# A change to a kernel

A Trainium2 kernel in raw Bass. Each change is traced through the code before it is run; then its result is given, and at the end why.

## The inputs

From the reference program:

~~~python
kernel_name = 'mk_adaln_ffn_d1_seqx_r4_66b874'
~~~

The reference program's inputs, by name, type and shape:

~~~text
x: float32 [4, 512, 512]
cond_2048: float32 [4, 512]
L0_cond_W_emb: float32 [512, 1024]
L0_cond_b_emb: float32 [1024]
L0_cond_g_norm: float32 [512]
L0_cond_W_qkv: float32 [512, 1536]
L0_cond_g_q: float32 [32]
L0_cond_g_k: float32 [32]
L0_cond_W_out: float32 [512, 512]
L0_ffn_ln1_w: float32 [512]
L0_ffn_ln2_w: float32 [512]
L0_ffn_kv_d_w: float32 [512, 128]
L0_ffn_q_d_w: float32 [512, 128]
L0_ffn_k_u_w: float32 [128, 256]
L0_ffn_v_u_w: float32 [128, 512]
L0_ffn_q_u_w: float32 [128, 256]
L0_ffn_rope_k_w: float32 [512, 256]
L0_ffn_rope_q_w: float32 [128, 256]
L0_ffn_o_w: float32 [512, 512]
L0_ffn_sh_gate: float32 [512, 256]
L0_ffn_sh_up: float32 [512, 256]
L0_ffn_sh_down: float32 [256, 512]
L0_ffn_r_gate: float32 [7, 512, 256]
L0_ffn_r_up: float32 [7, 512, 256]
L0_ffn_r_down: float32 [7, 256, 512]
L0_ffn_router_w: float32 [512, 7]
L0_ffn_router_b: float32 [7]
~~~

## The kernel

This version passes the check below. Parts that the changes do not touch are left out, as marked.

~~~python
from contextlib import ExitStack
import math
import numpy as np
import concourse.bass as bass
from concourse import mybir
F32 = mybir.dt.float32
F32R = mybir.dt.float32r
I32 = mybir.dt.int32
ALU = mybir.AluOpType
ACT = mybir.ActivationFunctionType
AX = mybir.AxisListType
P = 128
B, S, D = 4, 512, 512
NT, NC = S // P, D // P
H, DH = 16, 32
# ... lines 16 to 18 left out
NE, NR = 8, 7
NI = INNER // P
HPG, NG = P // DH, H * DH // P
SCALE = float(DH) ** -0.5
SCALING = 8.0
# ... lines 24 to 31 left out
OW = HALF + VW
# ... lines 33 to 52 left out
def beside_heads(k):
    i, j, after, at = k - 1, k + 1, k + 2, {}
# ... lines 55 to 70 left out
    if k == 0:
        square, norm, scale = normalize(j)
# ... lines 73 to 95 left out
    if after < NB:
        square, norm, scale = normalize(after)
# ... lines 98 to 144 left out
NSHARED = B * NT
NROUTED = (2 * B * S - NR) // P + NR
NTILES = NSHARED + NROUTED
ROUTED = range(NSHARED, NTILES)
SPARE = P
# ... lines 150 to 156 stand in the diff
    def __init__(self, name, sem, banks, no=None):
        self.banks, self.n, self.no = banks, len(banks), no
# ... lines 159 to 178 left out
def build(nc, x_d, cond_d, wemb_d, bemb_d, gnorm_d, wqkv_d, gq_d, gk_d, wout_d, ln1_d, ln2_d, kvd_d,
          qd_d, ku_d, vu_d, qu_d, rk_d, rq_d, ow_d, gate_d, up_d, down_d, rw_d, rb_d, cos_d, sin_d,
          out_d):
    dram = lambda name, shape: nc.dram_tensor(name, shape, F32, kind="Internal").ap()
    x1_s = dram("x1_s", (B, P, NT, D))
    acc_s = dram("acc_s", (B * S + SPARE, D))
    acc2_s = dram("acc2_s", (B * S + SPARE, D))
    x2_s = dram("x2_s", (B * S + SPARE, D))
    by_batch = lambda t: t[0:B * S].rearrange("(b t p) n -> b p t n", t=NT, p=P)
    split_s = dram("split_s", (NG, P, 4, S))
    with ExitStack() as ctx:
        sem = lambda name: ctx.enter_context(nc.semaphore(name))
        psum = ctx.enter_context(nc.psum_tensor("psum", [P, 8, 512], F32))
        at = lambda name, where, shape, dt=F32: nc.alloc_sbuf_tensor_at(name, shape, dt, offset=where)
# ... lines 193 to 201 left out
        ones, below = small("ones", [P, P]), small("below", [P, P])
        vcol = small("vcol", [P, 38])
        logits = small("logits", [P, B * NT, NE])
# ... lines 205 to 216 left out
        w_of = small("weight_of_slot", [P, NROUTED])
        expert_of = small("expert_of_tile", [P, NROUTED], I32)
# ... lines 219 to 228 left out
        yb = tiles("tile_y", [P, 2, D])
# ... lines 230 to 251 left out
        oh, ol = rest("o_hi", [P, NC, S], F32R), rest("o_lo", [P, NC, S], F32R)
# ... lines 253 to 263 left out
        es_raw = at("shared_raw", WEIGHTS_AT + 4 * (NC + NI) * 512, [P, NC + NI, 512])
        erh, erl = last_("routed_hi", [P, NR, NC + NI, 512], F32R), last_("routed_lo", [P, NR, NC + NI, 512], F32R)
        ew_size = 4 * (NC + NI) * 512
        er_lo_at = last_.where - NR * ew_size
# ... lines 268 to 279 stand in the diff
        count_i, tiles_i = work("count_int", [P, NE], I32), work("tiles_int", [P, NE], I32)
        ends = [work(f"tile_ends{i}", [P, 8 + NE]) for i in range(3)]
        slot = work("slot", [P, 2, B * NT])
        slot_i, part_i = work("slot_int", [P, 2, B * NT], I32), work("part_int", [P, 2, 2, B * NT], I32)
        part = work("part", [P, 2, 2, B * NT])
        upto, tok1 = work("upto", [P, P]), work("token_plus_1", [P, B * NT])
        ef, rf, rtmp = work("expert_f", [P, NROUTED]), work("row_f", [P, NROUTED]), work("row_tmp", [P, NROUTED])
# ... lines 287 to 294 left out
        spare_set = sem("spare_rows_set")
# ... lines 296 to 312 left out
        r_ld, acc_ok, acc_st, x2_st = sem("residuals_loaded"), sem("acc_ready"), sem("acc_stored"), sem("x2_rows_stored")
        lg_ok = sem("logits_ready")
        ring = Ring("ring", sem, (0, 1), RING_NO)
        sq = Ring("scores", sem, (2, 3, 6))
        sk = Ring("scoresT", sem, (4, 5))
        o = Ring("pv", sem, (7,))
# ... lines 319 to 325 stand in the diff
        h_mm, h_hi, h_lo = (sem(f"tile_{x}") for x in ("h_turned", "h_hi", "h_lo"))
# ... lines 327 to 343 stand in the diff
        W2_D, W2_KU, W2_Q, W2_VU = 0, 2048, 2304, 2816
        W2_CUT = [(n * 512, 512) for n in range(6)] + [(3072, 256)]
# ... lines 346 to 349 left out
        def _(sp):
# ... lines 351 to 405 left out
            def store_x2(i):
                sp.wait_ge(h_n, NT * (i - B + 1))
                sp.dma_start(by_batch(x2_s)[i - B], res[:, :, :]).then_inc(x2_st, 16)
# ... lines 409 to 411 left out
            for row, src in ((32, gq_d), (33, gk_d)):
                sp.dma_start(vrow[row:row + 1, :].rearrange("a (h d) -> a h d", d=DH),
                             src.rearrange("(a d) -> a d", a=1).unsqueeze(1).broadcast_to([1, HPG, DH])).then_inc(v_ld, 16)
# ... lines 415 to 421 left out
            sp.dma_start(rope[:, 1], sin_d.rearrange("(t p) r -> p t r", p=P)).then_inc(v2_ld, 16)
            sp.dma_start(rwt[:, :, 0:NR], rw_d.rearrange("(c p) e -> p c e", p=P)).then_inc(v2_ld, 16)
# ... lines 424 to 434 stand in the diff
                for a in range(2):
                    load_pair(0, 2 * g + a)
            load_x(1)
            place_rows(0)
            for k in range(NB):
                i, j = k - 1, k + 1
                for m in range(STEPS_H):
                    if max_turn(k * STEPS_H + m) is not None:
                        place_rows(max_turn(k * STEPS_H + m))
                    for key in BESIDE[k].get(m - 2, ()):
                        if key[0] == "turn":
                            {"k": store_k, "q": store_q}[key[3]](*key[1:3])
                    for next_, q in loads_at(m):
                        if k + next_ < NB and (k or m):
# ... lines 449 to 456 stand in the diff
                        store_x1(i)
                    if i >= 0 and phase(i) == 2 and m == 46:
# ... lines 459 to 461 left out
                    if k == B - 2 and m == 46:
# ... lines 463 to 467 left out
                        for to, width, src in ((W2_KU, 256, ku_d), (W2_Q, 256, qu_d), (W2_Q + 256, 256, rq_d),
                                               (W2_VU, 512, vu_d)):
                            sp.dma_start(w2_raw[:, to:to + width], src).then_inc(w2_ld, 16)
                    if k == B and m == 54:
                        ring.wait_full(sp, ("out", B - 1, NT - 1))
                        sp.dma_start(o2_raw[:, :, :], ow_d.rearrange("(c p) n -> p c n", p=P)).then_inc(o2_ld, 16)
                        sp.dma_start(ln2row[:, :], ln2_d.rearrange("(a n) -> a n", a=1).broadcast_to([P, D])).then_inc(o2_ld, 16)
                    if k == NB - 1 and m == 38:
                        ring.wait_full(sp, ("v", LAST, NT - 1))
                        for to, src in ((0, gate_d), (INNER, up_d)):
                            sp.dma_start(es_raw[:, 0:NC, to:to + INNER],
# ... lines 479 to 481 left out
            def load_rows(i):
# ... lines 483 to 495 stand in the diff
                                 src[1 + e].rearrange("(c p) i -> p c i", p=P)).then_inc(er_ld[e], 16)
                sp.dma_start(ew_raw[e][:, NC:, :], down_d[1 + e].rearrange("(c p) i -> p c i", p=P)).then_inc(er_ld[e], 16)
# ... lines 498 to 510 stand in the diff
            store_acc(LAST)
            load_expert(2)
            store_x2(LAST)
            for s in range(NSHARED):
                if s + 4 < NSHARED:
# ... lines 516 to 525 stand in the diff
                    load_expert(4)
                if s == 3:
                    sp.wait_ge(lg_ok, B)
                    load_expert(5)
                if s == 4:
                    load_expert(6)
            last2 = max(r for r in range(NROUTED) if to_second(r))
            sp.wait_ge(y_added[1], 16 * (last2 // 2 + 1))
            sp.wait_ge(y_mm, NSHARED)
            for b in range(B - 1):
                sp.dma_start(sum2[:, b], by_batch(acc2_s)[b]).then_inc(sum2_ld, 16)
            sp.wait_ge(y_mm, NTILES)
            sp.dma_start(sum2[:, B - 1], by_batch(acc2_s)[B - 1]).then_inc(sum2_ld, 16)
            for q in range(2):
                sp.wait_ge(y_added[q], 16 * (NROUTED // 2))
            for b in range(B):
                sp.dma_start(sum1[:, b], by_batch(acc_s)[b]).then_inc(sum_ld[b], 16)
# ... lines 543 to 547 left out
        def _(pe):
            def three(out, lhs, rhs):
                n = len(lhs)
                for i, ((ah, al), (bh, bl)) in enumerate(zip(lhs, rhs)):
                    nc.tensor.matmul(out, ah, bh, start=(i == 0), stop=False)
                    nc.tensor.matmul(out, al, bh, start=False, stop=False)
                    last = nc.tensor.matmul(out, ah, bl, start=False, stop=(i == n - 1))
                return last
            def turn(key, src):
                ring.wait_free(pe, key)
                for t in range(NT):
                    last = nc.tensor.transpose(psum[:, ring.bank(key), t * P:(t + 1) * P], src(t), ident[:, :])
# ... lines 560 to 578 left out
            def beside(key):
# ... lines 580 to 624 left out
                elif kind == "back":
# ... lines 626 to 628 left out
                    for t in range(NT):
                        last = nc.tensor.transpose(psum[:, ring.bank(key), t * P:t * P + OW],
# ... lines 631 to 658 left out
                elif kind == "router":
                    if at_[0] == 0:
# ... lines 661 to 665 left out
                        last = three(psum[0:NE, ring.bank(key), :], [(rwh[:, c, :], rwl[:, c, :]) for c in range(NC)], chans())
                    else:
                        ring.wait_read(pe, ("router", j, 0))
                        ring.wait_free(pe, key)
                        for t in range(NT):
                            last = nc.tensor.transpose(psum[:, ring.bank(key), t * NE:(t + 1) * NE],
                                                       junk[0:NE, t * P:(t + 1) * P], ident[0:NE, 0:NE])
                    ring.filled(last, key)
            def scores(M):
# ... lines 675 to 682 left out
                last = nc.tensor.matmul(psum[:, bank, 0:n], st[:, 0, t * P:(t + 1) * P], st[:, 1, 0:n],
                                        start=True, stop=not causal)
                if causal:
                    last = nc.tensor.matmul(psum[:, bank, t * P:n], mask[:, :], identr[:, :], start=False, stop=True)
# ... lines 687 to 693 left out
            def scores_t(M):
# ... lines 695 to 703 left out
                last = nc.tensor.matmul(psum[:, bank, lo:S], st[:, 1, t * P:(t + 1) * P], st[:, 0, lo:S],
                                        start=True, stop=not causal)
                if causal:
                    last = nc.tensor.matmul(psum[:, bank, lo:lo + P], identr[:, :], mask[:, :], start=False, stop=True)
# ... lines 708 to 725 left out
            for m in range(2 * NC):
                for c in range(NC):
                    last = nc.tensor.matmul(psum[:, 3, m * B:(m + 1) * B], wemb[:, c, m * P:(m + 1) * P],
# ... lines 729 to 752 left out
            def tile_turn(i):
# ... lines 754 to 761 left out
                for c in range(NC):
                    last = nc.tensor.transpose(psum[:, XB[i % 2], c * P:(c + 1) * P], xg[:, i % 2, c * P:(c + 1) * P],
                                               ident[:, :])
                last.then_inc(t_mm, 1)
            expert = {}
            def weight(i, n, c):
                if i not in ROUTED:
                    return (esh, esl)[n][:, c, :]
                return (erh, erl)[n][:, bass.ds(expert[i], 1), c, :].rearrange("p a n -> p (a n)")
            def gate_up(i, half):
                q = i % 2
                if half == 0:
# ... lines 774 to 785 stand in the diff
                    else:
                        sq.wait_read(pe, NSTEPS - 2 + i)
                for c in (2 * half, 2 * half + 1):
# ... lines 789 to 791 left out
                    last = nc.tensor.matmul(out, xth[:, q, c, :], weight(i, 1, c), start=False, stop=(c == NC - 1))
                if half == 1:
                    last.then_inc(g_mm, 1)
            def turn_h(i):
# ... lines 796 to 801 left out
                for n in range(NI):
                    last = nc.tensor.transpose(psum[:, HB, (q * NI + n) * P:(q * NI + n + 1) * P],
                                               hv[:, q, n * P:(n + 1) * P], ident[:, :])
                last.then_inc(h_mm, 1)
            def down(i):
                q = i % 2
                pe.wait_ge(h_lo, i + 1)
                if i:
                    pe.wait_ge(y_out, i)
                else:
                    o.wait_read(pe, NB * NPR - 1)
                for n in range(NI):
                    out = psum[:, YB, :]
                    nc.tensor.matmul(out, hth[:, q, n, :], weight(i, 0, NC + n), start=(n == 0), stop=False)
# ... lines 816 to 837 stand in the diff
            gate_up(0, 0)
# ... lines 839 to 842 left out
            for s in range(NTILES):
# ... lines 844 to 848 left out
                if s == X2_SLOT:
                    beside(("x2", LAST, 0))
# ... lines 851 to 859 stand in the diff
                    beside(("x2", LAST, 3))
                if s == ROUTER_SLOT:
                    beside(("router", LAST, 1))
        @block.scalar
        def _(act):
# ... lines 865 to 875 left out
            def beside(key):
# ... lines 877 to 934 left out
                        hi_of(key, split[:, {"q": 0, "k": 2}[c], :])
# ... lines 936 to 942 stand in the diff
            def max_rows(p):
# ... lines 944 to 1001 left out
            def split_expert(e, c):
# ... lines 1003 to 1009 stand in the diff
                                     ACT.Copy).then_inc(er_hi, 1)
            def hi_of_x(i):
# ... lines 1012 to 1014 left out
                nc.scalar.activation(xth[:, i % 2].rearrange("p c t -> p (c t)"), psum[:, XB[i % 2], :],
                                     ACT.Copy).then_inc(x_hi, 1)
# ... lines 1017 to 1021 left out
            def hi_of_h(i):
                act.wait_ge(h_mm, i + 1)
                if i >= 2:
                    act.wait_ge(y_mm, i - 1)
# ... lines 1026 to 1031 stand in the diff
            silu(0)
# ... lines 1033 to 1041 stand in the diff
                if s == X2_SLOT:
                    beside(("x2", LAST, 0))
                    beside(("x2", LAST, 1))
                if s + 1 < NTILES:
                    silu(s + 1)
# ... lines 1047 to 1055 stand in the diff
            nc.gpsimd.memset(vs[:, :, 0:P], 0.0).then_inc(c_ok, 1)
            nc.gpsimd.memset(ones[:, :], 1.0).then_inc(c_ok, 1)
            nc.gpsimd.memset(below[:, :], 1.0).then_inc(c_ok, 1)
# ... lines 1059 to 1065 left out
            nc.gpsimd.memset(oh[:, 0, :].bitcast(F32), 0.0).then_inc(c_ok, 1)
            pool.wait_ge(c_ok, CONSTANTS)
            def lo_of_value(key, hi, out):
                n = VALUE_NO[key]
                pool.wait_ge(v_hi, n + 1)
                nc.gpsimd.tensor_tensor(out, vs[:, n % 2, :], hi.bitcast(F32), ALU.subtract).then_inc(v_lo, 1)
# ... lines 1072 to 1142 left out
            def split_expert(e, c):
                pool.wait_ge(er_hi, 3 * EXPERT_ORDER.index(e) + c + 1)
                nc.gpsimd.tensor_tensor(erl[:, e, 2 * c:2 * c + 2, :], ew_raw[e][:, 2 * c:2 * c + 2, :],
                                        erh[:, e, 2 * c:2 * c + 2, :].bitcast(F32), ALU.subtract).then_inc(er_lo, 1)
            def gather(i):
                r = ROUTED.index(i)
                pool.wait_ge(t_mm, i - 1)
                nc.gpsimd.indirect_dma_start(xg[:, i % 2, :], None, x2_s[:, :],
                                             bass.IndirectOffsetOnAxis(ap=row_of[:, r:r + 1], axis=0))\
                    .then_inc(xg_got[i % 2], 16)
            def scatter(i):
                r = ROUTED.index(i)
                pool.wait_ge(y_out, i + 1)
                if r == 0:
                    for q in range(2):
                        pool.wait_ge(y_st[q], 16 * (NSHARED // 2))
                if r >= 2:
                    pool.wait_ge(y_added[r % 2], 16 * (r // 2))
                if r % 2 and not to_second(r):
                    pool.wait_ge(y_added[0], 16 * (r // 2 + 1))
# ... lines 1163 to 1195 stand in the diff
                    gather(s + 4)
                scatter(s)
        @block.vector
        def _(dve):
# ... lines 1200 to 1237 left out
            def beside(key):
# ... lines 1239 to 1277 left out
                elif kind == "rope":
# ... lines 1279 to 1289 left out
                    wide = lambda a, w: a.unsqueeze(1).broadcast_to([P, H, w])
# ... lines 1291 to 1304 left out
                elif kind == "back":
# ... lines 1306 to 1310 left out
                    to = oc[:, p // 2 % 2, :, p % 2 * 2 * DH:(p % 2 + 1) * 2 * DH].rearrange("p t (a d) -> p t a d", d=DH)
# ... lines 1312 to 1329 left out
                elif kind == "scale2":
# ... lines 1331 to 1335 left out
                    V.scalar_tensor_tensor(out=res[:, t, :], in0=res[:, t, :], scalar=rst2[:, 0, t:t + 1], in1=ln2row[:, :],
                                           op0=ALU.mult, op1=ALU.mult).then_inc(h_n, 1)
                elif kind == "upto":
                    ring.wait_full(dve, key)
                    bank = ring.bank(key)
                    glink(V.tensor_copy(upto[:, :], psum[:, bank, 0:P]))
                    glink(V.tensor_scalar(tok1[:, :], upto[:, 0:B * NT], float(P), 1.0, ALU.mult, ALU.add))
# ... lines 1343 to 1348 stand in the diff
                    for t_ in ends:
                        glink(V.memset(t_[:, 0:8], 0.0))
                    assert glink.n == STEP_CONST
                elif kind == "router":
# ... lines 1353 to 1355 left out
                    else:
                        V.tensor_tensor(logits[:, (j - B) * NT:(j - B + 1) * NT, :],
                                        psum[:, ring.bank(key), 0:NT * NE].rearrange("p (t e) -> p t e", e=NE),
                                        rb[:, :].unsqueeze(1).broadcast_to([P, NT, NE]), ALU.add).then_inc(lg_ok, 1)
                        dve.wait_ge(lg_ok, j - B + 1)
                        dve.sem_inc(ring.free[RING_NO[key] % 2], 1)
# ... lines 1362 to 1398 left out
            for M in range(NSTEPS):
                if M + LEAD < NSTEPS:
                    maximum(M + LEAD)
                if M < NSTEPS:
                    k, m = divmod(M, STEPS_H)
                    for key in BESIDE[k].get(m, ()):
                        if key[0] == "w2":
                            n = key[1]
                            if n < NC:
                                dve.wait_ge(w2_ld, 7 * 16)
                                w = w2_raw[:, n * 512:(n + 1) * 512]
                                V.tensor_scalar(w, w, vcol[:, 28 + n:29 + n], None, ALU.mult).then_inc(w2_sc, 1)
                        elif key[0] not in ("wo1", "wo2", "ws"):
                            beside(key)
            def lo_of_x(i):
                dve.wait_ge(x_hi, i + 1)
                V.tensor_tensor(xtl[:, i % 2].rearrange("p c t -> p (c t)"), psum[:, XB[i % 2], :],
                                xth[:, i % 2].rearrange("p c t -> p (c t)").bitcast(F32), ALU.subtract).then_inc(x_lo, 1)
            def hidden(i):
# ... lines 1418 to 1421 left out
                V.tensor_tensor(hv[:, q, :], psum[:, GB[q], INNER:], sg[:, q, :], ALU.mult).then_inc(h_v, 1)
            def lo_of_h(i):
                q = i % 2
                dve.wait_ge(h_hi, i + 1)
# ... lines 1426 to 1444 stand in the diff
                glink(V.tensor_tensor(ti, pr, over_last(best[:, k, :], NR), ALU.is_equal))
                glink(V.scalar_tensor_tensor(out=ti, in0=over_tokens(upto[:, 0:NR], NR), scalar=-float(NR), in1=ti,
                                            op0=ALU.add, op1=ALU.mult))
                glink(V.tensor_reduce(low[:, :], ti, AX.X, ALU.min))
                glink(V.scalar_tensor_tensor(out=top[:, k, :, 0:NR], in0=over_tokens(upto[:, 0:NR], NR), scalar=-float(NR),
                                            in1=over_last(low[:, :], NR), op0=ALU.add, op1=ALU.is_equal))
            def choose_first():
                dve.wait_ge(g_exp, 1)
# ... lines 1453 to 1458 left out
            def choose_second():
# ... lines 1460 to 1462 left out
                for d in (1, 2, 4, 8):
                    src, at_ = counts[at_], 2 if at_ == 1 else 1
                    glink(V.tensor_tensor(counts[at_][:, 8:, :], src[:, 8:, :], src[:, 8 - d:8 - d + B * NT, :], ALU.add))
                assert glink.n == STEP_COUNTED
            def weigh_and_place():
                glink(V.tensor_tensor(wsum[:, 0, :], best[:, 0, :], best[:, 1, :], ALU.add))
                glink(V.reciprocal(wsum[:, 1, :], wsum[:, 0, :]))
# ... lines 1470 to 1475 stand in the diff
                glink(V.tensor_scalar(tiles_i[:, :], count_i[:, :], 7, None, ALU.logical_shift_right))
                glink(V.tensor_copy(ends[0][:, 8:], tiles_i[:, :]))
                at_ = 0
                for d in (1, 2, 4):
                    src, at_ = ends[at_], 2 if at_ == 1 else 1
# ... lines 1481 to 1512 stand in the diff
                tok = psum[:, 1, 0:NROUTED]
# ... lines 1514 to 1521 stand in the diff
                                erh[:, e, 2 * c:2 * c + 2, :].bitcast(F32), ALU.subtract).then_inc(er_lo2, 1)
# ... lines 1523 to 1531 left out
            for s in range(NTILES):
# ... lines 1533 to 1541 left out
                if s == ROUTER_SLOT:
                    beside(("router", LAST, 0))
                if s + 1 < NTILES:
                    hidden(s + 1)
# ... lines 1546 to 1552 stand in the diff
                if s == ROUTER_SLOT:
                    beside(("router", LAST, 1))
                if s == CHOOSE_SLOT:
                    choose_first()
                if s == CHOOSE_SLOT + 1:
                    choose_second()
# ... lines 1559 to 1577 stand in the diff
            for b in range(B):
                dve.wait_ge(sum_ld[b], 16)
                for t in range(NT):
                    V.tensor_tensor(sum1[:, b, t, :], sum1[:, b, t, :], sum2[:, b, t, :], ALU.add).then_inc(summed, 1)
# ... lines 1582 to 1610 left out
~~~

## The check

Each version is built for the chip and then run in the instruction-level simulator with its race detector on. The run must end, and the outputs must be finite and agree with the reference within bounds. A version can fail by a data race, a semaphore race, a deadlock, NaN or inf, wrong values, a read of memory that it has not written, or a refusal by the build. The simulator fills memory that was never written with NaN and refuses most reads of bytes that still belong to an earlier tile. The race detector takes semaphore waits and drains, with what follows from them, as order. Queue order serves between TensorE's matmuls and transposes, except in the row-tile case below; on another engine it does not order a compute instruction's write after an earlier compute instruction's read, whatever the distance. It also counts as data races, when nothing orders them, two engines on one PSUM bank and 32-partition quadrant, reads included; two matmuls from different row tiles of one tiling mode into one bank and quadrant; and two Pool instructions in which different Q7 cores both read or both write the same 16 partitions, the cores being counted from each operand's start partition. A wait on an engine's compute instruction covers its earlier compute instructions. Most reads of SBUF or PSUM bytes last written under another tensor's name are refused, padding included.

## Change 1, to the kernel above

~~~diff
--- before.py
+++ after.py
@@ -150,7 +150,9 @@
 def to_second(r):
     return r % 2 and r < NROUTED - 1
 EXPERT_ORDER = (1, 3, 2, 4, 5, 6, 0)
-BY_POOL, BY_DVE = EXPERT_ORDER[:5], EXPERT_ORDER[5:]
+BY_DVE = ((6, 2), (0, 0), (0, 1), (0, 2))
+BY_POOL = [(e, c) for e in EXPERT_ORDER for c in range(3) if (e, c) not in BY_DVE]
+PAY = 3
 SMALL_AT, TILES_AT, TILES_SIZE = 1152, 8160, 24576
 WEIGHTS_AT, SBUF_END = TILES_AT + TILES_SIZE, 229344
 class Ring:
@@ -268,12 +270,15 @@
         ew_raw = [at(f"expert{e}_raw", er_lo_at + e * ew_size, [P, NC + NI, 512]) for e in range(NR)]
         assert rest.where <= last_.where <= SBUF_END
         work = Strip(last_.where - ew_size * 2 * NR)
-        onehot = at("row_onehot", work.where, [P, 2, NT, P])
+        onehot = at("row_onehot", work.where, [P, 2, NT, P], F32R)
+        passed = at("tile_ends_passed", work.where, [P, NROUTED, NR - 1])
         top = work("top", [P, 2, B * NT, NE])
         prob, tied = work("router_probs", [P, B * NT, NE]), work("router_ties", [P, B * NT, NE])
         slot_e = work("slot_by_expert", [P, B * NT, NE])
         counts = [work(f"counts{i}", [P, 8 + B * NT, NE]) for i in range(3)]
-        hit, load = work("tile_hit", [P, NT, NROUTED]), work("tile_payload", [P, 2, NT, 2, NROUTED])
+        work.where -= 4 * (8 + B * NT) * NE
+        hit, load = work("tile_hit", [P, NT, NROUTED]), work("tile_payload", [P, 2, NT, PAY, NROUTED], F32R)
+        payload = work("payload", [P, 2, B * NT, PAY])
         spare1 = work("spare_plus_1", [P, 1])
         best, low = work("best", [P, 2, B * NT]), work("lowest", [P, B * NT])
         wsum, wtop = work("wsum", [P, 2, B * NT]), work("wtop", [P, 2, B * NT])
@@ -319,7 +324,7 @@
         es_ld, es_hi, es_lo = (sem(f"shared_{x}") for x in ("loaded", "hi", "lo"))
         er_ld = [sem(f"expert{e}_loaded") for e in range(NR)]
         er_hi, er_lo, er_lo2 = (sem(f"expert_{x}") for x in ("hi", "lo_by_pool", "lo_by_dve"))
-        xg_ld, acc_ld, y_st = ([sem(f"tile_{x}{i}") for i in range(2)] for x in ("rows_loaded", "acc_loaded", "stored"))
+        xg_ld, y_st = ([sem(f"tile_{x}{i}") for i in range(2)] for x in ("rows_loaded", "stored"))
         xg_got, y_added = ([sem(f"tile_{x}{i}") for i in range(2)] for x in ("rows_gathered", "added"))
         t_mm, x_hi, x_lo = (sem(f"tile_{x}") for x in ("turned", "x_hi", "x_lo"))
         g_mm, g_silu, h_v = (sem(f"tile_{x}") for x in ("gate_up", "silu", "h"))
@@ -327,17 +332,21 @@
         y_mm, y_out = sem("tile_down"), sem("tile_y")
         g_exp, g_step, g_mm_r = sem("router_exp"), sem("router_steps"), sem("router_products")
         routed, out_st = sem("slots_ready"), sem("output_stored")
+        experts_known = sem("expert_of_tile_ready")
         sum2_ld, sum_ld = sem("second_sums_loaded"), [sem(f"sums_loaded{b}") for b in range(B)]
         summed = sem("sums_added")
         XB, GB, HB, YB = (4, 5), (2, 3), 6, 7
-        X2_SLOT, ROUTER_SLOT, CHOOSE_SLOT, COUNT_SLOT, TABLE_SLOT, READ_SLOT = 1, 2, 3, 5, 7, 11
-        STEP_CONST, STEP_FIRST, STEP_COUNTED, STEP_SLOTS, STEP_EXPERTS, STEP_CHUNK = 10, 18, 28, 38, 53, 8
-        HI_SLOT = ((0, 1, 0), (0, 1, 1), (1, 1, 2), (2, 3, 0), (2, 3, 1), (3, 3, 2), (3, 2, 0), (4, 2, 1), (4, 2, 2),
-                   (5, 4, 0), (5, 4, 1), (6, 4, 2), (6, 5, 0), (7, 5, 1), (7, 5, 2), (8, 6, 0), (8, 6, 1), (9, 6, 2),
-                   (12, 0, 0), (12, 0, 1), (13, 0, 2))
+        X2_SLOT, ROUTER_SLOT, CHOOSE_SLOT, COUNT_SLOT, READ_SLOT = 1, 2, 3, 5, 12
+        STEP_CONST, STEP_FIRST, STEP_COUNTED, STEP_PLACED, STEP_SLOTS, STEP_CHUNK = 11, 19, 29, 41, 47, 3
+        HI_SLOT = ((0, 1, 0), (0, 1, 1), (0, 1, 2), (1, 3, 0), (2, 3, 1), (3, 3, 2), (4, 2, 0), (4, 2, 1), (5, 2, 2),
+                   (5, 4, 0), (6, 4, 1), (6, 4, 2), (7, 5, 0), (7, 5, 1), (8, 5, 2), (8, 6, 0), (9, 6, 1), (9, 6, 2),
+                   (13, 0, 0), (13, 0, 1), (13, 0, 2))
+        POOL_SLOT = {(1, 2): 1, (3, 0): 2, (3, 1): 2, (3, 2): 3, (2, 0): 4, (2, 1): 5, (2, 2): 6, (4, 0): 7, (4, 1): 8,
+                     (4, 2): 9, (5, 0): 10, (5, 1): 11, (5, 2): 12, (6, 0): 13, (6, 1): 14}
+        TABLE_MID, TABLE_LATE = {8: (0,), 9: (2,), 10: (3,), 11: (5,), 12: (6, 7)}, {8: (1,), 10: (4,)}
         CHUNKS = 2 * B
         def step_chunk(n):
-            return STEP_EXPERTS + (n + 1) * NT
+            return STEP_SLOTS + (n + 1) * STEP_CHUNK
         CONSTANTS, MEMORY = 8, 4
         def before(key, kind):
             return sum(x[0] == kind for x in IN_ORDER[:IN_ORDER.index(key)])
@@ -424,11 +433,8 @@
             sp.dma_start(rb[:, 0:NR], rb_d.rearrange("(a e) -> a e", a=1).broadcast_to([P, NR])).then_inc(v2_ld, 16)
             sp.dma_start(o1_raw[:, :, :], wout_d.rearrange("(c p) n -> p c n", p=P)).then_inc(o1_ld, 16)
             sp.wait_ge(c_ok, CONSTANTS)
-            for t_ in (acc_s, x2_s):
+            for t_ in (acc_s, acc2_s, x2_s):
                 sp.dma_start(t_[B * S:, :], oh[:, 0, :].bitcast(F32)).then_inc(spare_set, 16)
-            def clear_second(a, b):
-                to = acc2_s.rearrange("(t p) n -> p t n", p=P)[:, a:b]
-                sp.dma_start(to, oh[:, 0, :].bitcast(F32).unsqueeze(1).broadcast_to([P, b - a, D])).then_inc(spare_set, 16)
             for g in range(2):
                 store_k(0, g)
                 store_q(0, g)
@@ -449,8 +455,6 @@
                             load_pair(k + next_, q)
                     if i >= B and m == 14:
                         load_residuals(i)
-                    if k == 0 and m in (6, 14, 30):
-                        clear_second(*{6: (0, 6), 14: (6, 12), 30: (12, 17)}[m])
                     if m == (22 if k == 0 else 6) and k + 2 < NB:
                         load_x(k + 2)
                     if i >= 0 and phase(i) == 1 and m == 46:
@@ -483,13 +487,9 @@
                 if i >= 2:
                     sp.wait_ge(t_mm, i - 1)
                 sp.dma_start(xg[:, i % 2, :], x2_s[i * P:(i + 1) * P, :]).then_inc(xg_ld[i % 2], 16)
-            def load_acc(i):
-                if i >= 2:
-                    sp.wait_ge(y_st[i % 2], 16 * (i // 2))
-                sp.dma_start(yb[:, i % 2, :], acc_s[i * P:(i + 1) * P, :]).then_inc(acc_ld[i % 2], 16)
             def store(i):
                 sp.wait_ge(y_out, i + 1)
-                sp.dma_start(acc_s[i * P:(i + 1) * P, :], yb[:, i % 2, :]).then_inc(y_st[i % 2], 16)
+                sp.dma_start(acc2_s[i * P:(i + 1) * P, :], yb[:, i % 2, :]).then_inc(y_st[i % 2], 16)
             def load_expert(e):
                 for at_, src in ((0, gate_d), (INNER, up_d)):
                     sp.dma_start(ew_raw[e][:, 0:NC, at_:at_ + INNER],
@@ -498,13 +498,10 @@
             for i in range(2):
                 sp.wait_ge(x2_st, 16 * (B - 1))
                 load_rows(i)
-            sp.wait_ge(acc_st, 16 * (B - 1))
-            for i in range(2):
-                load_acc(i)
             sk.wait_full(sp, NSTEPS - 1)
-            load_expert(1)
             for i in range(2, 4):
                 load_rows(i)
+            load_expert(1)
             load_expert(0)
             ring.wait_full(sp, ("out", LAST, NT - 1))
             load_expert(3)
@@ -516,10 +513,6 @@
                     if s + 4 == 3 * NT:
                         sp.wait_ge(x2_st, 16 * B)
                     load_rows(s + 4)
-                if 2 <= s + 1 < NSHARED:
-                    if s + 1 == 3 * NT:
-                        sp.wait_ge(acc_st, 16 * B)
-                    load_acc(s + 1)
                 store(s)
                 if s == 1:
                     sp.wait_ge(acc_st, 16 * B)
@@ -774,12 +767,13 @@
                     if i == 0:
                         pe.wait_ge(es_lo, NC + NI)
                     if i == ROUTED.start:
-                        pe.wait_ge(er_lo, 3 * len(BY_POOL))
-                        pe.wait_ge(er_lo2, 3 * len(BY_DVE))
-                        pe.wait_ge(routed, 1)
+                        pe.wait_ge(experts_known, 1)
                     if i in ROUTED:
                         r = ROUTED.index(i)
                         expert[i] = pe.value_load(expert_of[0:1, r:r + 1], min_val=0, max_val=NR - 1)
+                    if i == ROUTED.start:
+                        pe.wait_ge(er_lo, len(BY_POOL))
+                        pe.wait_ge(er_lo2, len(BY_DVE))
                     pe.wait_ge(x_lo, i + 1)
                     if i >= 2:
                         pe.wait_ge(h_v, i - 1)
@@ -816,22 +810,20 @@
                     nc.tensor.matmul(out, htl[:, q, n, :], weight(i, 0, NC + n), start=False, stop=False)
                     last = nc.tensor.matmul(out, hth[:, q, n, :], weight(i, 1, NC + n), start=False, stop=(n == NI - 1))
                 last.then_inc(y_mm, 1)
-            def routing(s):
-                if s == COUNT_SLOT:
-                    pe.wait_ge(g_step, STEP_COUNTED)
-                    flat = lambda t, j: t[:, j:j + B * NT, :].rearrange("p j e -> p (j e)")
-                    nc.tensor.matmul(psum[:, 0, 0:P], below[:, :], flat(counts[0], 8), start=True, stop=False)
-                    nc.tensor.matmul(psum[:, 0, 0:P], ones[:, :], flat(counts[2], 7), start=False, stop=True)
-                    nc.tensor.matmul(psum[:, 0, P:P + NE], ones[:, :], counts[2][:, 7 + B * NT, :], start=True, stop=True)\
-                        .then_inc(g_mm_r, 1)
-                for n in (2 * (s - TABLE_SLOT) - 2, 2 * (s - TABLE_SLOT) - 1):
-                    if 0 <= n < CHUNKS:
-                        pe.wait_ge(g_step, step_chunk(n))
-                        for j in range(NT):
-                            last = nc.tensor.matmul(psum[:, 1, 0:2 * NROUTED], onehot[:, n % 2, j, :],
-                                                    load[:, n % 2, j].rearrange("p a n -> p (a n)"),
-                                                    start=(n == 0 and j == 0), stop=(n == CHUNKS - 1 and j == NT - 1))
-                        last.then_inc(g_mm_r, 1)
+            def count_product():
+                pe.wait_ge(g_step, STEP_COUNTED)
+                flat = lambda t, j: t[:, j:j + B * NT, :].rearrange("p j e -> p (j e)")
+                nc.tensor.matmul(psum[:, 0, 0:P], below[:, :], flat(counts[0], 8), start=True, stop=False)
+                nc.tensor.matmul(psum[:, 0, 0:P], ones[:, :], flat(counts[2], 7), start=False, stop=True)
+                nc.tensor.matmul(psum[:, 0, P:P + NE], ones[:, :], counts[2][:, 7 + B * NT, :], start=True, stop=True)\
+                    .then_inc(g_mm_r, 1)
+            def table_product(n):
+                pe.wait_ge(g_step, step_chunk(n))
+                for j in range(NT):
+                    last = nc.tensor.matmul(psum[:, 1, 0:PAY * NROUTED], onehot[:, n % 2, j, :],
+                                            load[:, n % 2, j].rearrange("p a n -> p (a n)"),
+                                            start=(n == 0 and j == 0), stop=(n == CHUNKS - 1 and j == NT - 1))
+                last.then_inc(g_mm_r, 1)
             tile_turn(0)
             tile_turn(1)
             beside(("back", LAST, NPR - 1))
@@ -851,9 +843,14 @@
                     beside(("x2", LAST, 1))
                 if s == ROUTER_SLOT:
                     beside(("router", LAST, 0))
-                routing(s)
+                for n in TABLE_MID.get(s, ()):
+                    table_product(n)
                 if s + 1 < NTILES:
                     gate_up(s + 1, 1)
+                if s == COUNT_SLOT:
+                    count_product()
+                for n in TABLE_LATE.get(s, ()):
+                    table_product(n)
                 down(s)
                 if s == X2_SLOT:
                     beside(("x2", LAST, 2))
@@ -936,7 +933,7 @@
                 elif kind == "turn_o":
                     c, = at_
                     if j == 0 and c == 0:
-                        act.wait_ge(spare_set, 5 * 16)
+                        act.wait_ge(spare_set, 3 * 16)
                     if j and c == 0:
                         ring.wait_full(act, ("out", j - 1, NT - 1))
                     hi_of(key, oh[:, c, :])
@@ -1003,7 +1000,7 @@
                 if c == 0:
                     act.wait_ge(er_ld[e], 48)
                     if e == 0:
-                        act.wait_ge(routed, 1)
+                        act.wait_ge(experts_known, 1)
                     if e == 2:
                         act.wait_ge(x2_st, 16 * B)
                 nc.scalar.activation(erh[:, e, 2 * c:2 * c + 2, :], ew_raw[e][:, 2 * c:2 * c + 2, :],
@@ -1026,6 +1023,12 @@
                 q = i % 2
                 nc.scalar.activation(hth[:, q].rearrange("p n t -> p (n t)"), psum[:, HB, q * INNER:(q + 1) * INNER],
                                      ACT.Copy).then_inc(h_hi, 1)
+            def shared_out(i):
+                q = i % 2
+                act.wait_ge(y_mm, i + 1)
+                if i >= 2:
+                    act.wait_ge(y_st[q], 16 * (i // 2))
+                nc.scalar.activation(yb[:, q, :], psum[:, YB, :], ACT.Copy, scale=1.0 / SCALING).then_inc(y_out, 1)
             hi_of_x(0)
             hi_of_x(1)
             beside(("turn_o", LAST, NC - 1))
@@ -1033,9 +1036,6 @@
             for t in range(NT):
                 beside(("square2", LAST, t))
             for s in range(NTILES):
-                if s == CHOOSE_SLOT:
-                    act.wait_ge(lg_ok, B)
-                    nc.scalar.activation(tied[:, :, :], logits[:, :, :], ACT.Exp, scale=-1.0).then_inc(g_exp, 1)
                 hi_of_h(s)
                 if s + 2 < NTILES:
                     hi_of_x(s + 2)
@@ -1047,9 +1047,16 @@
                 if s == X2_SLOT:
                     beside(("x2", LAST, 2))
                     beside(("x2", LAST, 3))
-                for at_, e, c in HI_SLOT:
-                    if s == at_:
-                        split_expert(e, c)
+                pieces = [(e, c) for at_, e, c in HI_SLOT if s == at_]
+                for e, c in pieces[:1]:
+                    split_expert(e, c)
+                if s < NSHARED:
+                    shared_out(s)
+                if s == CHOOSE_SLOT - 1:
+                    act.wait_ge(lg_ok, B)
+                    nc.scalar.activation(tied[:, :, :], logits[:, :, :], ACT.Exp, scale=-1.0).then_inc(g_exp, 1)
+                for e, c in pieces[1:]:
+                    split_expert(e, c)
         @block.gpsimd
         def _(pool):
             nc.gpsimd.memset(ident[:, :], 0.0).then_inc(c_ok, 1)
@@ -1163,33 +1170,20 @@
                 nc.gpsimd.indirect_dma_start((acc2_s if to_second(r) else acc_s)[:, :],
                                              bass.IndirectOffsetOnAxis(ap=row_of[:, r:r + 1], axis=0),
                                              yb[:, i % 2, :], None, compute_op=ALU.add).then_inc(y_added[r % 2], 16)
+            def get_rows():
+                pool.wait_ge(routed, 1)
+                pool.wait_ge(x2_st, 16 * B)
+                for n in range(2):
+                    gather(ROUTED.start + n)
             pool.wait_ge(h_n, NT * B)
-            for c in range(3):
-                split_expert(1, c)
-            split_expert(3, 0)
-            pool.wait_ge(g_step, STEP_FIRST)
-            split_expert(3, 1)
-            pool.wait_ge(g_step, STEP_COUNTED)
-            split_expert(3, 2)
-            split_expert(2, 0)
-            pool.wait_ge(g_step, STEP_SLOTS)
-            split_expert(2, 1)
-            pool.wait_ge(g_step, STEP_EXPERTS)
-            split_expert(2, 2)
-            split_expert(4, 0)
-            pool.wait_ge(g_step, step_chunk(1))
-            split_expert(4, 1)
-            pool.wait_ge(g_step, step_chunk(3))
-            split_expert(4, 2)
-            pool.wait_ge(g_step, step_chunk(5))
-            split_expert(5, 0)
-            pool.wait_ge(g_step, step_chunk(7))
-            split_expert(5, 1)
-            split_expert(5, 2)
-            pool.wait_ge(routed, 1)
+            for e, c in BY_POOL:
+                if (e, c) in POOL_SLOT:
+                    pool.wait_ge(h_hi, POOL_SLOT[e, c] + 1)
+                if (e, c) == (6, 0):
+                    get_rows()
+                split_expert(e, c)
             pool.wait_ge(acc_st, 16 * B)
-            pool.wait_ge(x2_st, 16 * B)
-            for n in range(4):
+            for n in range(2, 4):
                 gather(ROUTED.start + n)
             for s in ROUTED:
                 if s + 4 in ROUTED:
@@ -1343,6 +1337,7 @@
                     glink(V.tensor_scalar(spare1[:, :], psum[:, bank, P:P + 1], float(B * S + 1), None, ALU.add))
                     glink(V.tensor_tensor(tok1[:, :], tok1[:, :], psum[:, bank, P:P + 1].broadcast_to([P, B * NT]), ALU.add))
                     dve.sem_inc(ring.free[RING_NO[key] % 2], 1)
+                    glink(V.tensor_copy(payload[:, :, :, 0], tok1[:, :].unsqueeze(1).broadcast_to([P, 2, B * NT])))
                     glink(V.memset(counts[0][:, :, :], 0.0))
                     glink(V.memset(counts[1][:, 0:8, :], 0.0))
                     glink(V.memset(counts[2][:, 0:8, :], 0.0))
@@ -1426,19 +1421,13 @@
                 V.tensor_tensor(htl[:, q].rearrange("p n t -> p (n t)"), psum[:, HB, q * INNER:(q + 1) * INNER],
                                 hth[:, q].rearrange("p n t -> p (n t)").bitcast(F32), ALU.subtract).then_inc(h_lo, 1)
             def tile_out(i):
-                q = i % 2
+                q, r = i % 2, ROUTED.index(i)
                 dve.wait_ge(y_mm, i + 1)
-                if i not in ROUTED:
-                    dve.wait_ge(acc_ld[q], 16 * (i // 2 + 1))
-                    V.scalar_tensor_tensor(out=yb[:, q, :], in0=psum[:, YB, :], scalar=1.0 / SCALING, in1=yb[:, q, :],
-                                           op0=ALU.mult, op1=ALU.add).then_inc(y_out, 1)
+                if r < 2:
+                    dve.wait_ge(y_st[q], 16 * (NSHARED // 2))
                 else:
-                    r = ROUTED.index(i)
-                    if r < 2:
-                        dve.wait_ge(y_st[q], 16 * (NSHARED // 2))
-                    else:
-                        dve.wait_ge(y_added[q], 16 * (r // 2))
-                    V.tensor_scalar(yb[:, q, :], psum[:, YB, :], w_of[:, r:r + 1], None, ALU.mult).then_inc(y_out, 1)
+                    dve.wait_ge(y_added[q], 16 * (r // 2))
+                V.tensor_scalar(yb[:, q, :], psum[:, YB, :], w_of[:, r:r + 1], None, ALU.mult).then_inc(y_out, 1)
             def take_best(k):
                 pr, ti = prob[:, :, 0:NR], tied[:, :, 0:NR]
                 glink(V.tensor_reduce(best[:, k, :], pr, AX.X, ALU.max))
@@ -1470,6 +1459,8 @@
                 glink(V.scalar_tensor_tensor(out=wtop[:, :, :], in0=best[:, :, :], scalar=1.0 / SCALING,
                                             in1=wsum[:, 1, :].unsqueeze(1).broadcast_to([P, 2, B * NT]),
                                             op0=ALU.mult, op1=ALU.mult))
+                glink(V.tensor_copy(payload[:, :, :, 1].bitcast(F32R), wtop[:, :, :]))
+                glink(V.tensor_tensor(payload[:, :, :, 2], wtop[:, :, :], payload[:, :, :, 1], ALU.subtract))
                 dve.wait_ge(g_mm_r, 1)
                 pos = psum[:, 0, 0:P].rearrange("p (j e) -> p j e", e=NE)
                 glink(V.tensor_scalar(count_i[:, :], psum[:, 0, P:P + NE], float(P - 1), None, ALU.add))
@@ -1481,32 +1472,31 @@
                     glink(V.tensor_tensor(ends[at_][:, 8:], src[:, 8:], src[:, 8 - d:8 - d + NE], ALU.add))
                 glink(V.scalar_tensor_tensor(out=slot_e[:, :, :], in0=over_tokens(ends[1][:, 7:7 + NE], NE), scalar=float(P),
                                             in1=pos, op0=ALU.mult, op1=ALU.add))
-                assert glink.n == STEP_SLOTS
-            def slots_and_experts():
-                for k in range(2):
-                    glink(V.tensor_tensor(top[:, k, :, 0:NR], top[:, k, :, 0:NR], slot_e[:, :, 0:NR], ALU.mult))
-                    glink(V.tensor_reduce(slot[:, k, :], top[:, k, :, 0:NR], AX.X, ALU.add))
+                assert glink.n == STEP_PLACED
+            def find_slots():
+                both = top[:, :, :, 0:NR]
+                glink(V.tensor_tensor(both, both, slot_e[:, :, 0:NR].unsqueeze(1).broadcast_to([P, 2, B * NT, NR]), ALU.mult))
+                glink(V.tensor_reduce(slot[:, :, :], both, AX.X, ALU.add))
                 glink(V.tensor_copy(slot_i[:, :, :], slot[:, :, :]))
                 glink(V.tensor_scalar(part_i[:, 0], slot_i[:, :, :], 7, None, ALU.logical_shift_right))
                 glink(V.tensor_scalar(part_i[:, 1], slot_i[:, :, :], P - 1, None, ALU.bitwise_and))
                 glink(V.tensor_copy(part[:, :, :, :], part_i[:, :, :, :]))
-                n_ = upto[:, 0:NROUTED]
-                glink(V.tensor_scalar(ef[:, :], n_, ends[1][:, 8:9], None, ALU.is_ge))
-                for e in range(1, NR - 1):
-                    glink(V.scalar_tensor_tensor(out=ef[:, :], in0=n_, scalar=ends[1][:, 8 + e:9 + e], in1=ef[:, :],
-                                                op0=ALU.is_ge, op1=ALU.add))
-                glink(V.tensor_copy(expert_of[:, :], ef[:, :]))
-                assert glink.n == STEP_EXPERTS + 0
-            def fill_table(n):
-                k, j = n // B, slice(n % B * NT, n % B * NT + NT)
+                assert glink.n == STEP_SLOTS
+            def chunk_of(n):
+                return n // B, slice(n % B * NT, n % B * NT + NT)
+            def chunk_tiles(n):
+                k, j = chunk_of(n)
                 if n >= 2:
                     dve.wait_ge(g_mm_r, n)
-                some = lambda a, w: a.unsqueeze(1).broadcast_to([P, NT, w])
-                wide = lambda a, w: a.unsqueeze(2).broadcast_to([P, NT, w])
-                glink(V.tensor_tensor(hit[:, :, :], some(upto[:, 0:NROUTED], NROUTED), wide(part[:, 0, k, j], NROUTED), ALU.is_equal))
-                glink(V.tensor_tensor(load[:, n % 2, :, 0, :], hit[:, :, :], wide(tok1[:, j], NROUTED), ALU.mult))
-                glink(V.tensor_tensor(load[:, n % 2, :, 1, :], hit[:, :, :], wide(wtop[:, k, j], NROUTED), ALU.mult))
-                glink(V.tensor_tensor(onehot[:, n % 2, :, :], some(upto[:, :], P), wide(part[:, 1, k, j], P), ALU.is_equal))
+                assert glink.n == step_chunk(n - 1)
+                glink(V.tensor_tensor(hit[:, :, :], upto[:, 0:NROUTED].unsqueeze(1).broadcast_to([P, NT, NROUTED]),
+                                      part[:, 0, k, j].unsqueeze(2).broadcast_to([P, NT, NROUTED]), ALU.is_equal))
+                glink(V.tensor_tensor(load[:, n % 2, :, :, :], hit[:, :, :].unsqueeze(2).broadcast_to([P, NT, PAY, NROUTED]),
+                                      payload[:, k, j, :].unsqueeze(3).broadcast_to([P, NT, PAY, NROUTED]), ALU.mult))
+            def chunk_rows(n):
+                k, j = chunk_of(n)
+                glink(V.tensor_tensor(onehot[:, n % 2, :, :], upto[:, :].unsqueeze(1).broadcast_to([P, NT, P]),
+                                      part[:, 1, k, j].unsqueeze(2).broadcast_to([P, NT, P]), ALU.is_equal))
                 assert glink.n == step_chunk(n)
             def read_tables():
                 dve.wait_ge(g_mm_r, 1 + CHUNKS)
@@ -1514,8 +1504,16 @@
                 glink(V.tensor_scalar(rtmp[:, :], tok, 0.0, spare1[:, 0:1], ALU.is_equal, ALU.mult))
                 glink(V.tensor_tensor(rf[:, :], tok, rtmp[:, :], ALU.add))
                 glink(V.tensor_scalar(row_of[:, :], rf[:, :], -1.0, None, ALU.add))
+                dve.sem_inc(routed, 1)
+            def read_weights():
                 glink(V.tensor_copy(w_of[:, :], psum[:, 1, NROUTED:2 * NROUTED]))
-                dve.sem_inc(routed, 1)
+                glink(V.tensor_tensor(w_of[:, :], psum[:, 1, 2 * NROUTED:3 * NROUTED], w_of[:, :], ALU.add))
+            def find_experts():
+                glink(V.tensor_tensor(passed[:, :, :], upto[:, 0:NROUTED].unsqueeze(2).broadcast_to([P, NROUTED, NR - 1]),
+                                      ends[1][:, 8:8 + NR - 1].unsqueeze(1).broadcast_to([P, NROUTED, NR - 1]), ALU.is_ge))
+                glink(V.tensor_reduce(ef[:, :], passed[:, :, :], AX.X, ALU.add))
+                glink(V.tensor_copy(expert_of[:, :], ef[:, :]))
+                dve.sem_inc(experts_known, 1)
             def split_expert(e, c):
                 dve.wait_ge(er_hi, 3 * EXPERT_ORDER.index(e) + c + 1)
                 V.tensor_tensor(erl[:, e, 2 * c:2 * c + 2, :], ew_raw[e][:, 2 * c:2 * c + 2, :],
@@ -1546,7 +1544,8 @@
                 if s == 0:
                     beside(("scale2", LAST, 2))
                     beside(("scale2", LAST, 3))
-                tile_out(s)
+                if s in ROUTED:
+                    tile_out(s)
                 if s == X2_SLOT:
                     beside(("x2", LAST, 2))
                     beside(("x2", LAST, 3))
@@ -1559,19 +1558,36 @@
                 if s == COUNT_SLOT:
                     weigh_and_place()
                 if s == COUNT_SLOT + 1:
-                    slots_and_experts()
-                if TABLE_SLOT <= s < TABLE_SLOT + B:
-                    fill_table(2 * (s - TABLE_SLOT))
-                    fill_table(2 * (s - TABLE_SLOT) + 1)
+                    find_slots()
+                    chunk_tiles(0)
+                if s == COUNT_SLOT + 2:
+                    chunk_rows(0)
+                    chunk_tiles(1)
+                    chunk_rows(1)
+                if s == COUNT_SLOT + 3:
+                    chunk_tiles(2)
+                    chunk_rows(2)
+                    chunk_tiles(3)
+                if s == COUNT_SLOT + 4:
+                    chunk_rows(3)
+                    chunk_tiles(4)
+                    chunk_rows(4)
+                if s == COUNT_SLOT + 5:
+                    chunk_tiles(5)
+                    chunk_rows(5)
+                    chunk_tiles(6)
+                if s == COUNT_SLOT + 6:
+                    chunk_rows(6)
+                    chunk_tiles(7)
+                    chunk_rows(7)
                 if s == READ_SLOT:
                     read_tables()
+                    read_weights()
+                    find_experts()
                 if s == READ_SLOT + 1:
-                    split_expert(6, 0)
-                    split_expert(6, 1)
-                if s == READ_SLOT + 2:
                     split_expert(6, 2)
                     split_expert(0, 0)
-                if s == READ_SLOT + 3:
+                if s == READ_SLOT + 2:
                     split_expert(0, 1)
                     split_expert(0, 2)
             dve.wait_ge(sum2_ld, 16 * B)
~~~

### Trace

**Step 1. The hunks in order.**
- Constants: `BY_DVE` becomes four (expert, piece) pairs, `BY_POOL` the other 17, and `PAY = 3`.
- Work strip: `onehot` and `load` become F32R. `passed` is laid over `onehot`, `hit` starts on `counts[2]`, and `payload` is new.
- Semaphores: `acc_ld` goes and `experts_known` arrives. Slot and step constants are rewritten.
- SP: `clear_second` and `load_acc` go, shared tiles are stored to `acc2_s`, and `load_expert(1)` moves.
- PE: `routing` splits into `count_product` and `table_product`, and the wait before `value_load` changes.
- ACT: `spare_set` threshold 3*16, new `shared_out`, moved exp, pieces split around it.
- Pool: pacing by `h_hi`, and `get_rows` before piece (6,0).
- DVE: payload lines, `find_slots`, split chunks, `read_weights`, `find_experts`, `tile_out` for routed tiles only.

**Step 2. Do the step numbers agree?** The `upto` branch had 10 glinks (four before the memsets, three memsets of `counts`, three of `ends`). The payload copy makes 11 = `STEP_CONST`. First and counted keep their gaps of 8 and 10, giving 19 and 29. `weigh_and_place` had 10 and gains two: 41 = `STEP_PLACED`. `find_slots` has six: 47. A chunk has two plus one: 3. `chunk_tiles(0)` asserts `step_chunk(-1)` = 47, and `chunk_rows(7)` ends at 71. All agree.

**Step 3. Does the strip fit, and who owns the bytes?** `work` starts at `last_.where - ew_size*2*NR`, where `erh` starts, so expert 0's piece of 12288 bytes holds it. NROUTED is 4089//128 + 7 = 38.
- Offsets: `top` 0–1024, `prob` to 1536, `tied` to 2048, `slot_e` to 2560, `counts` at 2560, 3328 and 4096, ending at 4864. The subtraction of 768 returns to 4096.
- `hit` takes 608 (to 4704), `load` 2·4·3·38·4 = 3648 (to 8352), `payload` 384 (to 8736).
- The rest: 32 + 192 + 256 + 64 + 192 + 128 + 384 + 256 + 512 + 64 + 480 = 2560, to 11296.

That is under 12288 by 992. `payload` is new, `upto` and `tok1` move to other offsets in that piece, and `upto`, `tok1` and column 0 of `payload` are written during attention. Which attention tensors share those bytes is in lines left out, so that stays open.

**Step 4. Can `hit` or `load` overwrite `counts[2]` while PE reads it?** `count_product` reads it and increments `g_mm_r`. `weigh_and_place` runs `dve.wait_ge(g_mm_r, 1)` in slot 5, and `chunk_tiles(0)` follows in slot 6. Ordered. `onehot` half 0 covers `top`, `prob` and `tied`; `find_slots` is the last reader, and its glinks precede `chunk_rows(0)`. Half 1 covers `slot_e`, `counts[0]` and `counts[1]`; the PE read of `counts[0]` is also behind that wait. Each new tensor is fully written before PE reads it. `passed` is written after `dve.wait_ge(g_mm_r, 1 + CHUNKS)`, so `onehot` is finished.

The definition of `glink` is not printed, but its uses before `dve.sem_inc` fit an operation followed by a wait for its step.

**Step 5. Do the table buffers and slots cycle?** Product n leaves `g_mm_r` at n + 2. `chunk_tiles(n)` waits for n, which is product n-2 on the same parity.
- DVE chunks finish: 0 and 1 in slot 7, 2 in slot 8, 3 and 4 in slot 9, 5 in slot 10, 6 and 7 in slot 11.
- PE uses: 0 and 1 in slot 8, 2 in 9, 3 and 4 in 10, 5 in 11, 6 and 7 in 12. Each chunk is complete at least one DVE slot earlier.
- Reverse: in DVE slot 8 `chunk_tiles(3)` needs product 1, which PE issues after `gate_up(9, 1)` and before `down(8)`. Nothing before it needs DVE work later than that point. In slot 10 `chunk_tiles(6)` needs product 4, likewise late in PE slot 10. In slot 12 `read_tables` needs product 7, issued before `gate_up(13, 1)`, and DVE's `hidden(13)` follows that gate_up anyway.

No cycle.

**Step 6. Are the operands legal and the numbers exact enough?** `load` is written through [P,4,3,38] with inputs of three free dimensions, and the 3-D layout has room for three. The product is 114 fp32 columns, inside bank 1. One `start` clears the bank's `has_written` bits and fifteen matmul groups' worth of later products accumulate, as the PSUM page of the Trainium skill describes for a group. `read_weights` takes one PSUM input per instruction, which that page allows.

Could F32R rounding spoil row numbers? `tok1` runs to 2048, which takes 11 significant bits or a power of two. The width of F32R is not stated by the Trainium skill, yet the weight is split as value and remainder, so only the token needs exactness. 2047 is the worst case. Error here looks unlikely.

Correction to the count above: the group has 8·4 = 32 matmuls, with one start and 31 accumulating.

**Step 7. Is `shared_out` ordered on both sides?** It waits `y_mm` ≥ i + 1, then for i ≥ 2 `y_st[q]` ≥ 16·(i//2). For i = 2 that is store 0 complete; for i = 15, `y_st[1]` ≥ 112, seven stores. PE's `down(i)` waits `y_out` ≥ i, so bank 7 is read before rewriting.

Two engines now raise `y_out`: ACT to 16, then DVE. `tile_out(16)` waits `y_mm` 17, and `down(16)` waited `y_out` 16, so no increment is unordered. Its `yb` write waits all eight stores of that parity.

**Step 8. Does the accumulation still add up?** All sixteen shared tiles write `acc2_s` rows 0–2047, replacing the zero fill. Spare rows come from the second `spare_set` DMA of three, matching 3*16. The first scatter waits both `y_st` counts, and Pool waits `acc_st` 16*B earlier. Loading `acc2_s` waits `y_added[1]`, which follows those stores. The final sum is accumulator plus shared plus routed.

**Step 9. Early exp and expert pieces.** At the end of slot 2 ACT waits `lg_ok` B. DVE's router piece 1 needs PE after `down(2)`, and ACT has already done silu(3) and `shared_out(2)`. This closes. At slot 13 ACT's (0,0) waits `experts_known`, raised in DVE slot 12 after every read of the strip. Pieces (0,1) and (0,2) come after `shared_out(13)`; DVE asks for (0,0) in slot 13, after `lo_of_h(13)`, and for the others in slot 14.

**Step 10. Pool and SP.** `get_rows` needs `routed` (slot 12) and `t_mm` 15 and 16, which need only shared tiles. Piece (6,1) waits `h_hi` 15. PE's wait for `er_lo` 17 and `er_lo2` 4 equals the lists' lengths. `value_load` follows `experts_known`.

The removed SP wait for `acc_st` 16*(B-1) preceded `load_expert(1)`. Whether that region was a store's source is in left-out lines; printed, `load_expert(4)` carries the `acc_st` wait itself, and the load now comes after `t_mm` 2. `load_rows(2)` needs only turned tile 0, so the move does not block.

**Step 11. Weighing.** No printed line yields a fault. The riskiest new access is `hit`/`load` over `counts[2]`, closed by `dve.wait_ge(g_mm_r, 1)`. What remains is aliasing in unseen lines, for the moved strip tensors and the expert 1 load; a data race would be the likeliest failure. The forecast is a pass.

Verdict before the run: it passes the check (chance of passing: 80 in 100).

### Result

The version passed the check. It also gave the right result on a Trainium2 chip.

## Why change 1 passed

A near version failed with a data race:

~~~text
RaceCondition: Single-core race (core 0)
WRITE(routed_hi_120) without proper synchronization with prior op READ(tile_ends_passed_130) which is DVE instruction #1369, but this WRITE is only synchronized with DVE instructions through #1365.
Prior Instruction I-19006 : DVE TensorReduce wait:S[router_steps]>=77 out=[dt.float32@expert_f_157_set:[[38, 128], [1, 38]]] in=[dt.float32@tile_ends_passed_130_set:[[228, 128], [6, 38], [1, 6]]] op=AluOpType.add axis=AxisListType.X  update:S[router_steps]++1
[cut]
~~~

From that version to this one:

~~~diff
--- before.py
+++ after.py
@@ -1001,5 +1001,5 @@
                     act.wait_ge(er_ld[e], 48)
                     if e == 0:
-                        act.wait_ge(routed, 1)
+                        act.wait_ge(experts_known, 1)
                     if e == 2:
                         act.wait_ge(x2_st, 16 * B)
~~~

The likeliest break was the shared memory at the start of the routed experts' high parts. `passed` is placed at `work.where`, where `erh` starts, and fills 38·6·4 = 912 bytes. ACT's `split_expert(0, 0)` writes 2·512·4 = 4096 bytes of expert 0 there.

`read_tables` now raises `routed` early, so that gathers can start before `read_weights` and `find_experts`. A wait on `routed` therefore no longer covers the last use of the strip. `act.wait_ge(experts_known, 1)` does: `dve.sem_inc(experts_known, 1)` stands after the compare, the reduce and the copy into `expert_of`.

The near version kept `act.wait_ge(routed, 1)`. Its message names WRITE(routed_hi_120) against DVE #1369, the TensorReduce reading `passed`, with order only through #1365. The steps agree: the table chunks end at 71, `read_tables` makes 74, `read_weights` 76 and the compare 77, the value the reduce waits for. Four instructions back, #1365 is the `dve.sem_inc(routed, 1)` or, if that is not numbered, the `row_of` write just before it. The writer's engine is cut; it is likely ACT's piece (0, 0).

The deciding rule comes from the message: a wait covers an engine's instructions only up to the one it is tied to. The Trainium skill's overview agrees that engines meet only through semaphores.

The trace in hindsight. The forecast was right. Step 9 decided it: (0,0) waits `experts_known`, "raised in DVE slot 12 after every read of the strip". The near version's race is what that closes. The last step ranked `hit`/`load` over `counts[2]` as the riskiest access instead; that is sound (`dve.wait_ge(g_mm_r, 1)`), but the near version broke elsewhere.

The trace itself corrected the accumulation count in step 6 to 31. The strip's 11296 bytes, the 71 table steps and the 17 and 4 pieces recount correctly.

Steps 3 and 10 left open the moved strip tensors and the moved expert 1 load, whose neighbours are in left-out lines; step 4 inferred `glink`. Step 6 guessed that F32R keeps the token numbers. The simulator pass settles these doubts for the checker, and the chip run gave the right result as well.

To carry over. When a completion signal is moved earlier or split in two, check for every waiter that overwrites aliased memory that its signal follows the last read of the overlaid tensors, not merely the result it was named for.
